# A change to a kernel

A Trainium2 kernel in raw Bass. Each change is traced through the code before it is run; then its result is given, and at the end why.

## The inputs

The reference program's inputs, by name, type and shape:

~~~text
x: float32 [16, 100, 256]
ctx_768: float32 [16, 361, 192]
mask_BxS2_bk0: bool [16, 361]
g_xattn: float32 [4]
g_ffn: float32 [4]
L0_xattn_ln_x_g: float32 [192]
L0_xattn_ln_x_b: float32 [192]
L0_xattn_ln_l_g: float32 [256]
L0_xattn_ln_l_b: float32 [256]
L0_xattn_qn_g: float32 [64]
L0_xattn_kn_g: float32 [64]
L0_xattn_Wq: float32 [256, 256]
L0_xattn_Wkv: float32 [512, 192]
L0_xattn_Wlkv: float32 [512, 256]
L0_xattn_Wo: float32 [256, 256]
L0_xattn_bo: float32 [256]
L0_ffn_router_w: float32 [256, 8]
L0_ffn_router_b: float32 [8]
L0_ffn_w1: float32 [8, 256, 2048]
L0_ffn_b1: float32 [8, 2048]
L0_ffn_w2: float32 [8, 1024, 256]
L0_ffn_b2: float32 [8, 256]
L1_xattn_Wq: float32 [256, 512]
L1_xattn_Wk: float32 [192, 512]
L1_xattn_Wv: float32 [192, 512]
L1_xattn_Wo: float32 [512, 256]
L1_xattn_bo: float32 [256]
L1_ffn_Ws1: float32 [256, 128]
L1_ffn_Ws2: float32 [128, 256]
L1_ffn_W1: float32 [8, 256, 128]
L1_ffn_W2: float32 [8, 128, 256]
L1_ffn_Wr: float32 [256, 8]
L2_xattn_Wq: float32 [256, 256]
L2_xattn_Wk: float32 [256, 192]
L2_xattn_Wv: float32 [256, 192]
L2_xattn_Wo: float32 [256, 256]
L2_xattn_bo: float32 [256]
L2_ffn_gate_w: float32 [8, 256]
L2_ffn_weight: float32 [8, 256, 256]
L3_xattn_ln1_g: float32 [256]
L3_xattn_ln1_b: float32 [256]
L3_xattn_ln2_g: float32 [192]
L3_xattn_ln2_b: float32 [192]
L3_xattn_Wq: float32 [256, 256]
L3_xattn_bq: float32 [256]
L3_xattn_Wk: float32 [192, 256]
L3_xattn_bk: float32 [256]
L3_xattn_Wv: float32 [192, 256]
L3_xattn_bv: float32 [256]
L3_xattn_Wo: float32 [256, 256]
L3_xattn_bo: float32 [256]
L3_ffn_slot_init: float32 [64, 256]
L3_ffn_w1: float32 [512, 128]
L3_ffn_b1: float32 [128]
L3_ffn_w2: float32 [128, 64]
L3_ffn_b2: float32 [64]
L3_ffn_tau: float32 [1]
L3_ffn_Wih: float32 [768, 256]
L3_ffn_Whh: float32 [768, 256]
L3_ffn_bih: float32 [768]
L3_ffn_bhh: float32 [768]
L3_ffn_wq: float32 [256, 64]
L3_ffn_bq: float32 [64]
L3_ffn_wk: float32 [256, 64]
L3_ffn_bk: float32 [64]
L3_ffn_wv: float32 [256, 256]
L3_ffn_bv: float32 [256]
L3_ffn_ln_g: float32 [256]
L3_ffn_ln_b: float32 [256]
L3_ffn_wvp: float32 [256, 256]
L3_ffn_bvp: float32 [256]
L3_ffn_wo: float32 [256, 256]
L3_ffn_bo: float32 [256]
~~~

## The kernel

This version passes the check below. Parts that the changes do not touch are left out, as marked.

~~~python
from contextlib import ExitStack
import concourse.bass as bass
from concourse import mybir
ALU = mybir.AluOpType
ACT = mybir.ActivationFunctionType
F32 = mybir.dt.float32
U8 = mybir.dt.uint8
U32 = mybir.dt.uint32
I32 = mybir.dt.int32
AXX = mybir.AxisListType.X
B, T, D = 16, 100, 256
NC, DC = 361, 192
P = 128
# ... lines 14 to 16 left out
HALF = DC // 2
CW = (HALF, HALF)
# ... lines 19 to 31 left out
STEPS = tuple(sum(len(g) for g in gs) for gs in GROUPS)
# ... lines 33 to 37 left out
E1, HID1 = 8, 128
E2 = 8
NS, TOPS, DQ = 64, 8, 64
BY_CHUNK = (4, 3, 0, 1, 2)
# ... lines 42 to 48 stand in the diff
    def __getattr__(self, name):
        return self.by_name[name]
def signals(nc, ctx, phase, names):
    return Named(**{n: ctx.enter_context(nc.semaphore(f"{phase}_{n}")) for n in names.split()})
class Signal:
    def __init__(self, sem, before):
        self.sem, self.before = sem, before
def raised_by_attention(L):
    H, own_ctx = HEADS[L], L in (0, 3)
    per_batch = {"ln_ctx": 10 * own_ctx, "rstd_ctx": own_ctx, "ln_x": 4 * NORMS[L], "rstd_x": NORMS[L],
                 "proj": STEPS[L], "copied": STEPS[L], "mask_row": L == 0, "qk_rms": 4 * 5 * (L == 0), "rqk": 5 * (L == 0),
                 "scores": H, "maxed": MAXES[L] * H, "exped": H, "probs_turned": H, "probs_copied": H, "pv": H,
# ... lines 61 to 63 left out
    counts.update(ctx_in0=16 * B, ctx_in1=16 * B, mask_in0=8 * B * (L == 0), mask_in1=8 * B * (L == 0), cleared=1)
    return counts
def two_follow(t, more):
    return more and not (isinstance(t, int) and t == B - 2)
def wait_for(eng, signal, count):
    if isinstance(count, int) and count <= 0:
        return
    eng.wait_ge(signal.sem, signal.before + count)
def apart(eng):
    eng.nop(nofuse=True)
def wait_count(eng, sem, count):
    if isinstance(count, int) and count <= 0:
        return
    eng.wait_ge(sem, count)
def pipelined(eng, prepare, attend, finish, n=B):
    prepare(0, 0)
    attend(0, 0, True)
    attend(1, 1, True)
    with eng.Fori(1, n // 2 - 1) as i:
        attend(2 * i, 0, True)
        attend(2 * i + 1, 1, True)
    attend(n - 2, 0, True)
    attend(n - 1, 1, False)
    finish(n - 1, 1)
# ... lines 88 to 93 left out
def flamingo_kernel(nc, a, out):
    ctx = ExitStack()
    with ctx:
        def sb(name, shape, dt=F32):
            return ctx.enter_context(nc.sbuf_tensor(name, shape, dt))
        def ps(name, shape):
            return ctx.enter_context(nc.psum_tensor(name, shape, F32))
        X = sb("X", [P, B, D])
        ident = sb("ident", [P, P])
        gates = sb("gates", [P, 8])
        x_st6 = sb("x_st6", [P, B, 6])
        neg_half = sb("neg_half", [P, 32])
        work = sb("work", [P, WORK])
        bank = [ps(f"bank{i}", [P, 512]) for i in range(8)]
# ... lines 108 to 124 left out
        def resident(phase, name, chunks, parts=P):
# ... lines 126 to 134 left out
        def column(phase, name, chunks=1):
# ... lines 136 to 169 left out
        ones = sb("ones", [P, P])
        zeros = sb("zeros", [P, D])
        iota = row(1, "iota")
        ew0 = resident(1, "F0_router_w", 2)
        eb0 = row(1, "F0_router_b")
        ew1 = resident(3, "F1_Wr", 2)
        up1 = resident(3, "F1_up", 2)
        down1 = resident(3, "F1_down", 1 + E1)
        ew2 = resident(5, "F2_gateT", 2)
# ... lines 179 to 181 left out
        start = signals(nc, ctx, "start", "x_loaded consts gates gates_done neg_half scaled zeros")
        loaded = [ctx.enter_context(nc.semaphore(f"weights_loaded_{p}")) for p in range(8)]
        n_loads = [0] * 8
        for p, _, _ in loads:
            n_loads[p] += 1
        ended = ctx.enter_context(nc.semaphore("phase_ended"))
        stored = ctx.enter_context(nc.semaphore("stored"))
        shared = signals(nc, ctx, "attn", " ".join(raised_by_attention(0)))
        at = []
        for L in range(4):
            before = {n: sum(raised_by_attention(k)[n] for k in range(L)) for n in raised_by_attention(0)}
            at.append(Named(**{n: Signal(sem, before[n]) for n, sem in shared.by_name.items()}))
# ... lines 194 to 202 stand in the diff
                      "attn_copied comm y_stats rstd_y y_normed y_turned y_copied values values_done mixed mixed_copied "
                      "out resid")
        area = Area()
# ... lines 206 to 226 left out
        unused_by_3 = area.at
# ... lines 228 to 234 left out
        PT_bank = (bank[2], bank[3])
        O_bank = bank[4]
# ... lines 237 to 245 stand in the diff
        IF = [area.take(2) for _ in range(2)]
        ED = [area.take(6) for _ in range(2)]
        WF = [area.take(9) for _ in range(2)]
        WB = [area.take(8) for _ in range(2)]
        mixture = area.at
        XR0 = area.take(B, D)
        OH = area.take(B, E0)
        LGA, V8A, I8A = area.take(B, E0), area.take(B, 8), area.take(B, 8, dt=U32)
# ... lines 254 to 267 left out
        TR = [area.take(D) for _ in range(2)]
        TT = [area.take(2, P) for _ in range(2)]
# ... lines 270 to 281 stand in the diff
        MEAN = area.take(2, 1)
        GH = area.take(3 * D)
        HG = [area.take(T) for _ in range(2)]
        LV = area.take(B, 8)
        pair = [Named(AL=area.take(2, NS), ALP=area.take(2, P), AS=area.take(2), AR=area.take(2),
                                ALT=area.take(T), DEN=area.take(1), SU=area.take(D), SUT=area.take(2, P),
                                at=area.at, RZ=area.take(2 * D), NN=area.take(D), S=area.take(D), ST=area.take(2, P),
# ... lines 289 to 292 left out
        LS, LR = [work[:, w.at:w.at + B * NS].rearrange("p (b n) -> p b n", b=B) for w in pair]
# ... lines 294 to 321 left out
        def end(eng):
            eng.drain().then_inc(ended, 1)
# ... lines 324 to 327 left out
        def _(sp):
# ... lines 329 to 386 left out
            def routed_experts():
# ... lines 388 to 390 left out
                def load(i, j):
# ... lines 392 to 402 left out
                    sp.dma_start(TR[j][:, :], sorted_x[bass.ds(i * P, P), :]).then_inc((s.rows_in0, s.rows_in1)[j], 16)
# ... lines 404 to 407 left out
                    sp.dma_start(B2[j][:, :], a["F0_b2"][one, :].broadcast_to([P, D])).then_inc((s.w2_in0, s.w2_in1)[j], 16)
                def store(i, j):
                    sp.wait_ge(s.y_copied, i + 1)
                    apart(sp)
                    sp.dma_start(sorted_y[bass.ds(i * P, P), :], YR[j][:, :]
# ... lines 413 to 415 left out
                with sp.Fori(1, TILES0 // 2) as i:
                    for j in range(2):
                        load(2 * i + j, j)
# ... lines 419 to 428 stand in the diff
                if p % 2 == 0:
                    attention(p // 2)
# ... lines 431 to 436 left out
            sp.dma_start(out.rearrange("b t d -> t b d"), X[0:T, :, :]).then_inc(stored, 16)
            sp.wait_ge(stored, 16)
        @block.gpsimd
        def _(pool):
            nc.gpsimd.memset(zeros[:, :], 0.0).then_inc(start.zeros, 1)
            nc.gpsimd.memset(ones[:, :], 1.0).then_inc(start.zeros, 1)
# ... lines 443 to 473 left out
            def rstd_x(s, p, last=True):
                begin(pool, p)
                pool.wait_ge(s.ln_x, B + 1)
                nc.gpsimd.tensor_tensor(Frs[0:T, :], Frs[0:T, :], neg_half[0:T, 0:B], ALU.pow).then_inc(s.rstd_x, 1)
                if last:
                    end(pool)
            def routed_experts():
                s = mx0
                rstd_x(s, 1, last=False)
                pool.wait_ge(s.places, PLACED)
                pool.wait_ge(s.zeroed, 16)
                for t in range(B):
                    nc.gpsimd.indirect_dma_start(sorted_x, bass.IndirectOffsetOnAxis(PI[0:T, t:t + 1], 0), XR0[0:T, t, :],
# ... lines 487 to 489 left out
                pool.wait_ge(s.y_stored1, 8 * TILES0)
                for t in range(B):
# ... lines 492 to 501 stand in the diff
                def one(u, k):
                    pool.wait_ge(s.y_stats, 4 * (u + 1))
# ... lines 504 to 508 left out
                end(pool)
# ... lines 510 to 515 left out
        def _(act):
            act.wait_ge(start.gates, 16)
            nc.scalar.activation(gates[:, :], gates[:, :], ACT.Tanh).then_inc(start.gates_done, 1)
# ... lines 519 to 521 left out
            def attention(L):
# ... lines 523 to 531 left out
                def step(t, j, n):
                    src = J_bank[(j * STEPS[L] + n) % 2]
                    wait_for(act, s.proj, STEPS[L] * t + n + 1)
                    if L == 3:
                        if n == 0:
                            for c in range(2):
                                ins = nc.scalar.activation(XT[j][:, c, 0:T], src[:, c * T:(c + 1) * T], ACT.Identity,
                                                           bias=x_bias[3][:, c:c + 1], scale=x_gain[3][:, c:c + 1])
                        elif n in (1, 2):
                            c, m = n - 1, CW[n - 1]
                            ins = nc.scalar.activation(CT[j][0:m, c, :], src[0:m, 0:NKP], ACT.Identity,
                                                       bias=ctx_bias[3][0:m, c:c + 1], scale=ctx_gain[3][0:m, c:c + 1])
                        elif n == 3:
                            for m in range(2):
                                ins = nc.scalar.activation(QT[j][:, m, :], src[:, m * T:(m + 1) * T], ACT.Identity,
                                                           bias=bq3s[:, m:m + 1], scale=scale)
# ... lines 548 to 590 left out
                def o_copy(t, j):
                    wait_for(act, s.o_turned, t + 1)
                    wait_for(act, s.out, t)
                    if L == 3:
                        for c in range(2):
                            m = CW[c]
                            ins = nc.scalar.activation(OT[0:m, c, :], R_bank[0:m, c * T:(c + 1) * T], ACT.Identity,
                                                       bias=ctx_bias[3][0:m, c:c + 1], scale=ctx_gain[3][0:m, c:c + 1])
# ... lines 599 to 603 left out
                def v_copy(t, j):
                    wait_for(act, s.valued, t + 1)
                    for m in range(2):
                        ins = nc.scalar.activation(OT[:, 2 + m, :], R_bank[:, m * T:(m + 1) * T], ACT.Identity,
                                                   bias=bv3[:, m:m + 1])
                    ins.then_inc(s.v_copied.sem, 1)
                def prepare(t, j):
                    for n in range(STEPS[L]):
                        step(t, j, n)
                def attend(t, j, more):
# ... lines 614 to 637 left out
                pipelined(act, prepare, attend, finish)
                end(act)
            def x_copy(s, t, j):
# ... lines 641 to 649 stand in the diff
                act.wait_ge(loaded[1], 16 * n_loads[1])
                in_turn(act, lambda t, j: x_copy(s, t, j))
                def rows_copy(i, j):
                    act.wait_ge(s.rows_turned, i + 1)
                    nc.scalar.copy(TT[j][:, :, :], bank[0][:, 0:2 * P].rearrange("p (c t) -> p c t", c=2)
                                   ).then_inc(s.rows_copied, 1)
                def tile(i, j, more):
                    for f in range(HID0 // P):
                        n = 8 * i + f
                        act.wait_ge(s.gate, n + 1)
                        wait_count(act, s.hidden, n - 1)
                        nc.scalar.activation(SG[f % 2][:, :], bank[2 + f % 2][:, 0:P], ACT.Sigmoid,
                                             bias=B1[j][:, 8 + f:9 + f]).then_inc(s.sigmoid, 1)
                    if more:
                        rows_copy(i + 1, 1 - j)
                pipelined(act, rows_copy, tile, lambda i, j: None, TILES0)
                end(act)
# ... lines 667 to 706 stand in the diff
                begin(act, 7)
                act.wait_ge(s.w_in, 16 * len(slot_loads))
                def prepare(t, j):
                    x_copy(s, t, j)
                def attend(t, j, more):
                    act.wait_ge(s.hidden, t + 1)
                    if isinstance(t, int) and t == 0:
                        act.wait_ge(s.consts, 9)
                    nc.scalar.activation(HG[j][:, :], bank[1 + j][:, 0:T], ACT.Gelu, bias=Sb1[:, 0:1]).then_inc(s.gelu, 1)
                    if more:
                        prepare(t + 1, 1 - j)
                pipelined(act, prepare, attend, lambda t, j: None)
                def weights(u, k):
# ... lines 720 to 723 left out
                    ins.then_inc(s.exped, 1)
# ... lines 725 to 772 left out
        def _(dve):
# ... lines 774 to 776 left out
            def attention(L):
# ... lines 778 to 929 left out
                def prepare(t, j):
                    norms(0, 0)
                    norms(1, 1)
                    if L == 0:
                        mask_row(0, 0)
                        mask_row(1, 1)
                        for part in rms_parts:
                            part(0, 0)
                def attend(t, j, more):
# ... lines 939 to 958 left out
                pipelined(dve, prepare, attend, residual)
                end(dve)
            def x_stats(s, L):
                wait_for(dve, at[L].x_stats, B)
                for t in range(B):
                    nc.vector.bn_aggr(Fmv[0:T, t, :], x_st6[0:T, t, :]).then_inc(s.ln_x, 1)
                dve.wait_ge(s.ln_x, B)
                nc.vector.tensor_scalar(Frs[0:T, :], Fmv[0:T, :, 1], LN_EPS, None, ALU.add).then_inc(s.ln_x, 1)
                dve.wait_ge(s.rstd_x, 1)
            def x_norm(s, t, j):
                wait_count(dve, s.x_turned, t - 1)
# ... lines 970 to 997 stand in the diff
                dve.wait_ge(loaded[1], 16 * n_loads[1])
                x_stats(s, 0)
                def prepare(t, j):
                    x_norm(s, t, j)
                    dve.wait_ge(s.ln_x, B + 1 + t + 1)
                    nc.vector.tensor_copy(XR0[0:T, bass.ds(t, 1), :].rearrange("p o d -> p (o d)"), FX[j][0:T, :]
                                          ).then_inc(s.xr_copied, 1)
                def attend(t, j, more):
                    if more:
                        prepare(t + 1, 1 - j)
                    dve.wait_ge(s.logits, t + 1)
                    nc.vector.tensor_tensor(LGA[0:T, bass.ds(t, 1), :].rearrange("p o e -> p (o e)"), bank[1][0:T, 0:E0],
                                            eb0[0:T, :], ALU.add).then_inc(s.route, 1)
# ... lines 1011 to 1015 left out
                for t in range(B):
                    nc.vector.max_index(I8A[0:T, t, :], V8A[0:T, t, :], LGA[0:T, t, :]).then_inc(s.route, 1)
# ... lines 1018 to 1068 left out
                nc.vector.tensor_tensor(PLACE[0:T, :, :], PLACE[0:T, :, :], OH[0:T, :, :], ALU.mult).then_inc(s.places, 1)
# ... lines 1070 to 1074 left out
                def tile(i, j):
                    for f in range(HID0 // P):
# ... lines 1077 to 1081 left out
                        nc.vector.scalar_tensor_tensor(AC[:, f, :], bank[4 + f % 2][:, 0:P], B1[j][:, f:f + 1],
                                                       SG[f % 2][:, :], ALU.add, ALU.mult).then_inc(s.hidden, 1)
# ... lines 1084 to 1088 left out
                nc.vector.scalar_tensor_tensor(X[0:T, :, :], XR0[0:T, :, :], gates[0:T, 4:5], X[0:T, :, :], ALU.mult, ALU.add
                                               ).then_inc(s.resid, 1)
                end(dve)
# ... lines 1092 to 1197 stand in the diff
                begin(dve, 7)
                x_stats(s, 3)
                for k in range(2):
# ... lines 1201 to 1206 left out
                nc.vector.tensor_scalar(TAU[:, 1:2], TAU[:, 0:1], -1.0, None, ALU.mult).then_inc(s.consts, 1)
                dve.wait_ge(s.consts, 3)
                nc.vector.tensor_scalar(MEAN[:, :, :], MEAN[:, :, :], 1.0 / NS, None, ALU.mult).then_inc(s.consts, 1)
# ... lines 1210 to 1213 left out
                nc.vector.reciprocal(TAU[:, 0:1], TAU[:, 1:2]).then_inc(s.consts, 1)
# ... lines 1215 to 1221 left out
                def prepare(t, j):
                    wait_count(dve, s.picked, 2 * (t - 1))
                    x_norm(s, t, j)
                def attend(t, j, more):
                    if more:
                        prepare(t + 1, 1 - j)
                    dve.wait_ge(s.ln_x, B + 1 + t + 1)
                    nc.vector.tensor_copy(XS[0:T, bass.ds(t, 1), 0:D].rearrange("p o d -> p (o d)"), FX[j][0:T, :]
                                          ).then_inc(s.picked, 1)
                    dve.wait_ge(s.logits, t + 1)
                    nc.vector.tensor_tensor(LS[0:T, bass.ds(t, 1), :].rearrange("p o n -> p (o n)"), bank[3][0:T, 0:NS],
                                            Sb2[0:T, :], ALU.add).then_inc(s.picked, 1)
# ... lines 1234 to 1331 left out
                def residual(u, k):
                    dve.wait_ge(s.out, u + 1)
                    r = pair[k].RZ[0:T, :].rearrange("p (m d) -> p m d", m=2)
                    nc.vector.tensor_tensor(r, bank[4 * k + 2][0:T, :].rearrange("p (m d) -> p m d", m=2),
                                            Sbo[0:T, :].rearrange("p (o d) -> p o d", o=1).broadcast_to([T, 2, D]), ALU.add
                                            ).then_inc(s.resid, 1)
                    dve.wait_ge(s.resid, 2 * u + 1)
                    xt = X[0:T, bass.ds(2 * u, 2), :]
                    nc.vector.scalar_tensor_tensor(xt, r, gates[0:T, 7:8], xt, ALU.mult, ALU.add).then_inc(s.resid, 1)
# ... lines 1341 to 1352 left out
        def _(pe):
# ... lines 1354 to 1375 left out
                    def x_turn():
                        wait_for(pe, s.ln_x, 4 * NORMS[L] * (t + 1))
                        src = XN2[j] if NORMS[L] == 2 else XN[j]
                        for c in range(2):
                            ins = tr(dst[:, c * T:(c + 1) * T], src[0:T, c * P:(c + 1) * P], ident[0:T, 0:T])
                        return ins
# ... lines 1382 to 1503 left out
                def prepare(t, j):
                    for n in range(STEPS[L]):
                        step(t, j, n)
# ... lines 1507 to 1541 left out
            def x_turn(s, t, j):
                pe.wait_ge(s.ln_x, B + 1 + t + 1)
                wait_count(pe, s.x_copied, t)
                for c in range(2):
                    ins = nc.tensor.transpose(bank[0][:, c * T:(c + 1) * T], FX[j][0:T, c * P:(c + 1) * P], ident[0:T, 0:T])
                ins.then_inc(s.x_turned, 1)
            def logits(s, w, n_route, t, j):
                pe.wait_ge(s.x_copied, t + 1)
                wait_count(pe, s.route, n_route * (t - 1) + 1)
                for c in range(2):
                    ins = nc.tensor.matmul(bank[1][0:T, 0:8], FXT[j][:, c, :], w[:, c, :], start=(c == 0), stop=(c == 1))
                ins.then_inc(s.logits, 1)
            def routed_experts():
# ... lines 1555 to 1557 left out
                def attend(t, j, more):
                    pe.wait_ge(s.x_copied, t + 1)
                    if more:
                        x_turn(s, t + 1, 1 - j)
                    logits(s, ew0, 1, t, j)
# ... lines 1563 to 1575 left out
                def tile(i, j, more):
# ... lines 1577 to 1589 left out
                    pe.wait_ge(s.hidden, 8 * (i + 1))
# ... lines 1591 to 1593 left out
                        ins = nc.tensor.matmul(bank[6 + j][:, 0:D], AC[:, f, :], W2[j][:, f, :],
                                               start=(f == 0), stop=(f == HID0 // P - 1))
# ... lines 1596 to 1675 stand in the diff
                begin(pe, 7)
                pe.wait_ge(s.w_in, 16 * len(slot_loads))
# ... lines 1678 to 1686 left out
                def prepare(t, j):
                    x_turn(s, t, j)
                def attend(t, j, more):
                    pe.wait_ge(s.x_copied, t + 1)
# ... lines 1691 to 1693 left out
                    ins.then_inc(s.hidden, 1)
# ... lines 1695 to 1700 left out
                def turn(src, k):
                    for c in range(2):
                        ins = tr(bank[4 * k][:, c * P:(c + 1) * P], src[:, c * P:(c + 1) * P], ident[:, :])
                    return ins
# ... lines 1705 to 1839 left out
~~~

## The check

Each version is built for the chip and then run in the instruction-level simulator with its race detector on. The run must end, and the outputs must be finite and agree with the reference within bounds. A version can fail by a data race, a semaphore race, a deadlock, NaN or inf, wrong values, a read of memory that it has not written, or a refusal by the build. The simulator fills memory that was never written with NaN and refuses most reads of bytes that still belong to an earlier tile.

## Change 1, to the kernel above

~~~diff
--- before.py
+++ after.py
@@ -42,7 +42,22 @@
 SQUARES_AT = (0, 3, 6, 11, 15)
 PHASES = 8
 PLACED = 29
-WORK = 24600
+WORK = 25200
+NTOK = B * T
+TILES = -(-NTOK // P)
+GROUP = 4 * T
+Y_BANKS = 4
+FIRST_TILES = 3
+ROUTE_EXP1 = 1 + 2 * TILES + 1
+ROUTE_EXP2 = (1 + 2 * FIRST_TILES + 1, 1 + 3 * FIRST_TILES + 2 + 9 + 2 * (TILES - FIRST_TILES) + 1)
+def tile_rows(i):
+    return min(P, NTOK - i * P)
+def pieces(i):
+    lo, hi = i * P, i * P + tile_rows(i)
+    return [(b, max(lo, b * T) - b * T, min(hi, (b + 1) * T) - b * T, max(lo, b * T) - lo)
+            for b in range(lo // T, -(-hi // T))]
+def moved_by(i):
+    return 16 * sum(len(pieces(k)) for k in range(i % 2, i + 1, 2))
 class Named:
     def __init__(self, **by_name):
         self.by_name = by_name
@@ -194,9 +209,9 @@
         mx0 = signals(nc, ctx, "routed", "ln_x rstd_x x_turned x_copied logits route "
                       "xr_copied ranks places zeroed scattered rows_in0 rows_in1 w1_in0 w1_in1 w2_in0 w2_in1 rows_turned rows_copied value gate sigmoid hidden out "
                       "y_copied y_stored0 y_stored1 gathered resid")
-        mx1 = signals(nc, ctx, "squared", "ln_x rstd_x x_turned x_copied logits route exped ones hidden relu squared masked "
-                      "h_turned h_copied out resid")
-        mx2 = signals(nc, ctx, "linear", "ln_x rstd_x x_turned x_copied logits route exped out combined resid")
+        mx1 = signals(nc, ctx, "squared", "ln_x rstd_x x_turned x_copied logits route exped hidden relu squared out combined "
+                      "moved0 moved1 resid")
+        mx2 = signals(nc, ctx, "linear", "ln_x rstd_x x_turned x_copied logits route exped out combined moved0 moved1 resid")
         mx3 = signals(nc, ctx, "slots", "w_in consts const_sums ln_x rstd_x x_turned x_copied hidden gelu logits picked "
                       "exped alpha sums alpha_turned alpha_copied pooled pooled_turned pooled_copied gru_in rz_in rz_tanh "
                       "rz_done n_tanh slots_new s_turned s_copied qkv qk_copied v_done attn masked attn_exped attn_turned "
@@ -237,9 +252,10 @@
         R_bank = bank[5]
         J_bank = (bank[6], bank[7])
         area = Area()
+        Fmv, Frs = area.take(B, 2), area.take(B)
+        normed = area.at
         FX = [area.take(D) for _ in range(2)]
         FXT = [area.take(2, T) for _ in range(2)]
-        Fmv, Frs = area.take(B, 2), area.take(B)
         LG = [area.take(8) for _ in range(2)]
         V8 = [area.take(8) for _ in range(2)]
         I8 = [area.take(8, dt=U32) for _ in range(2)]
@@ -270,12 +286,15 @@
         SG = [area.take(P) for _ in range(2)]
         AC = area.take(HID0 // P, P)
         YR = [area.take(D) for _ in range(2)]
-        area.at = mixture
-        RL = [area.take(3 * HID1) for _ in range(3)]
-        SQ = [area.take(3 * HID1) for _ in range(3)]
-        HT = [area.take(3, T) for _ in range(3)]
-        area.at = mixture
-        ACC = area.take(D)
+        area.at = normed
+        GX = [area.take(D) for _ in range(4)]
+        GXT = area.take(2, NTOK)
+        GLG, GV8, GI8 = area.take(TILES, 8), area.take(TILES, 8), area.take(TILES, 8, dt=U32)
+        GIF, GED, GW, GWB = area.take(TILES, 2), area.take(5, TILES), area.take(TILES, 8), area.take(TILES, 8)
+        ACC = [area.take(D) for _ in range(2)]
+        YB = area.take(B, D)
+        RL = [area.take(GROUP) for _ in range(2)]
+        HS = area.take(1 + E1, NTOK)
         area.at = mixture
         XS = area.take(B, D + 1)
         ML = area.take(B, NS)
@@ -419,10 +438,18 @@
                         store(2 * i + j - 2, j)
                 store(TILES0 - 2, 0)
                 store(TILES0 - 1, 1)
+            def move_rows(s, chunks):
+                for i in range(TILES):
+                    sp.wait_ge(s.combined, chunks * (i + 1))
+                    for b, lo, hi, at_row in pieces(i):
+                        sp.dma_start(YB[lo:hi, b, :], ACC[i % 2][at_row:at_row + hi - lo, :]
+                                     ).then_inc((s.moved0, s.moved1)[i % 2], 16)
             def squared_experts():
                 begin(sp, 3)
+                move_rows(mx1, 1 + E1)
             def linear_experts():
                 begin(sp, 5)
+                move_rows(mx2, E2)
             def slot_mixer():
                 begin(sp, 7)
             for p in range(PHASES):
@@ -492,10 +519,18 @@
                     nc.gpsimd.indirect_dma_start(XR0[0:T, t, :], None, sorted_y,
                                                  bass.IndirectOffsetOnAxis(PI[0:T, t:t + 1], 0)).then_inc(s.gathered, 16)
                 end(pool)
+            def add_rows(s):
+                for b in range(B):
+                    for i in range(b * T // P, ((b + 1) * T - 1) // P + 1):
+                        pool.wait_ge((s.moved0, s.moved1)[i % 2], moved_by(i))
+                    nc.gpsimd.tensor_tensor(X[0:T, b, :], X[0:T, b, :], YB[0:T, b, :], ALU.add).then_inc(s.resid, 1)
+                end(pool)
             def squared_experts():
-                rstd_x(mx1, 3)
+                rstd_x(mx1, 3, last=False)
+                add_rows(mx1)
             def linear_experts():
-                rstd_x(mx2, 5)
+                rstd_x(mx2, 5, last=False)
+                add_rows(mx2)
             def slot_mixer():
                 s = mx3
                 rstd_x(s, 7, last=False)
@@ -641,9 +676,13 @@
                 act.wait_ge(s.x_turned, t + 1)
                 nc.scalar.copy(FXT[j][:, :, :], bank[0][:, 0:2 * T].rearrange("p (c t) -> p c t", c=2)
                                ).then_inc(s.x_copied, 1)
-            def exp_difference(s, n_route, t, j):
-                act.wait_ge(s.route, n_route * t + 4)
-                nc.scalar.activation(ED[j][0:T, 1:2], ED[j][0:T, 0:1], ACT.Exp).then_inc(s.exped, 1)
+            def pair_copy(s, u):
+                act.wait_ge(s.x_turned, u + 1)
+                nc.scalar.copy(GXT[:, :, 2 * T * u:2 * T * (u + 1)].rearrange("p c (m t) -> p m c t", m=2),
+                               bank[u % 2][:, 0:4 * T].rearrange("p (m c t) -> p m c t", m=2, c=2)).then_inc(s.x_copied, 1)
+            def exp_difference(s, n, lo, hi):
+                act.wait_ge(s.route, n)
+                nc.scalar.activation(GED[:, 1, lo:hi], GED[:, 0, lo:hi], ACT.Exp).then_inc(s.exped, 1)
             def routed_experts():
                 s = mx0
                 begin(act, 1)
@@ -667,40 +706,34 @@
             def squared_experts():
                 s = mx1
                 begin(act, 3)
-                def hidden(t, j, g):
-                    act.wait_ge(s.hidden, 3 * t + g + 1)
-                    nc.scalar.activation(RL[g][0:T, :], bank[2 + g][0:T, 0:3 * HID1], ACT.Relu).then_inc(s.relu, 1)
-                    act.wait_ge(s.relu, 3 * t + g + 1)
-                    nc.scalar.square(SQ[g][0:T, :], RL[g][0:T, :]).then_inc(s.squared, 1)
-                def prepare(t, j):
-                    x_copy(s, 0, 0)
-                    x_copy(s, 1, 1)
-                    exp_difference(s, 9, 0, 0)
-                    for g in range(3):
-                        hidden(0, 0, g)
-                def attend(t, j, more):
-                    if more:
-                        exp_difference(s, 9, t + 1, 1 - j)
-                    for g in range(3):
-                        if g == 2 and two_follow(t, more):
-                            x_copy(s, t + 2, j)
-                        if more:
-                            hidden(t + 1, 1 - j, g)
-                pipelined(act, prepare, attend, lambda t, j: None)
+                def hidden(g, c):
+                    n = (1 + E1) * g + c
+                    act.wait_ge(s.hidden, n + 1)
+                    wait_count(act, s.squared, n - 1)
+                    nc.scalar.activation(RL[n % 2][:, :], bank[n % 3][:, 0:GROUP], ACT.Relu).then_inc(s.relu, 1)
+                def squares(g, c):
+                    n = (1 + E1) * g + c
+                    act.wait_ge(s.relu, n + 1)
+                    nc.scalar.square(HS[:, c, g * GROUP:(g + 1) * GROUP], RL[n % 2][:, :]).then_inc(s.squared, 1)
+                for u in range(B // 2):
+                    pair_copy(s, u)
+                for g in range(B // 4):
+                    for c in range(1 + E1):
+                        hidden(g, c)
+                        if g + c > 0:
+                            squares(*divmod((1 + E1) * g + c - 1, 1 + E1))
+                        if g == 0 and c == 3:
+                            exp_difference(s, ROUTE_EXP1, 0, TILES)
+                squares(B // 4 - 1, E1)
                 end(act)
             def linear_experts():
                 s = mx2
                 begin(act, 5)
-                def prepare(t, j):
-                    x_copy(s, 0, 0)
-                    x_copy(s, 1, 1)
-                    exp_difference(s, 11, 0, 0)
-                def attend(t, j, more):
-                    if more:
-                        exp_difference(s, 11, t + 1, 1 - j)
-                    if two_follow(t, more):
-                        x_copy(s, t + 2, j)
-                pipelined(act, prepare, attend, lambda t, j: None)
+                for u in range(B // 2):
+                    pair_copy(s, u)
+                    if u == 1:
+                        exp_difference(s, ROUTE_EXP2[0], 0, FIRST_TILES)
+                exp_difference(s, ROUTE_EXP2[1], FIRST_TILES, TILES)
                 end(act)
             def slot_mixer():
                 s = mx3
@@ -970,28 +1003,41 @@
                 nc.vector.tensor_scalar(FX[j][0:T, :], X[0:T, bass.ds(t, 1), :].rearrange("p o d -> p (o d)"),
                                         Fmv[0:T, bass.ds(t, 1), 0:1].rearrange("p o n -> p (o n)"),
                                         Frs[0:T, bass.ds(t, 1)], ALU.subtract, ALU.mult).then_inc(s.ln_x, 1)
-            def choose(s, n, t, j, bias=None):
-                b = n * t
-                dve.wait_ge(s.logits, t + 1)
-                if bias is None:
-                    nc.vector.tensor_copy(LG[j][0:T, :], bank[1][0:T, 0:8]).then_inc(s.route, 1)
-                else:
-                    nc.vector.tensor_tensor(LG[j][0:T, :], bank[1][0:T, 0:8], bias[0:T, :], ALU.add).then_inc(s.route, 1)
-                dve.wait_ge(s.route, b + 1)
-                apart(dve)
-                nc.vector.max(V8[j][0:T, :], LG[j][0:T, :]).then_inc(s.route, 1)
-                dve.wait_ge(s.route, b + 2)
-                apart(dve)
-                nc.vector.max_index(I8[j][0:T, :], V8[j][0:T, :], LG[j][0:T, :]).then_inc(s.route, 1)
-                nc.vector.tensor_tensor(ED[j][0:T, 0:1], V8[j][0:T, 1:2], V8[j][0:T, 0:1], ALU.subtract).then_inc(s.route, 1)
-                dve.wait_ge(s.route, b + 3)
-                nc.vector.tensor_copy(IF[j][0:T, :], I8[j][0:T, 0:2]).then_inc(s.route, 1)
-            def first_weight(s, n, t, j):
-                dve.wait_ge(s.exped, t + 1)
-                nc.vector.tensor_scalar(ED[j][0:T, 2:3], ED[j][0:T, 1:2], 1.0, None, ALU.add).then_inc(s.route, 1)
-                dve.wait_ge(s.route, n * t + 6)
-                nc.vector.reciprocal(ED[j][0:T, 3:4], ED[j][0:T, 2:3]).then_inc(s.route, 1)
-                dve.wait_ge(s.route, n * t + 7)
+            def pair_norm(s, t):
+                wait_count(dve, s.x_turned, t // 2 - 1)
+                nc.vector.tensor_scalar(GX[t % 4][0:T, :], X[0:T, t, :], Fmv[0:T, t, 0:1], Frs[0:T, t:t + 1],
+                                        ALU.subtract, ALU.mult).then_inc(s.ln_x, 1)
+            def choose(s, n, lo, hi):
+                m = hi - lo
+                dve.wait_ge(s.logits, hi)
+                for i in range(lo, hi):
+                    k = tile_rows(i)
+                    nc.vector.tensor_copy(GLG[0:k, i, :], bank[7][0:k, 8 * i:8 * i + 8]).then_inc(s.route, 1)
+                dve.wait_ge(s.route, n + m)
+                for i in range(lo, hi):
+                    nc.vector.max(GV8[:, i, :], GLG[:, i, :]).then_inc(s.route, 1)
+                dve.wait_ge(s.route, n + 2 * m)
+                nc.vector.tensor_tensor(GED[:, 0, lo:hi], GV8[:, lo:hi, 1], GV8[:, lo:hi, 0], ALU.subtract).then_inc(s.route, 1)
+                for i in range(lo, hi):
+                    nc.vector.max_index(GI8[:, i, :], GV8[:, i, :], GLG[:, i, :]).then_inc(s.route, 1)
+                dve.wait_ge(s.route, n + 3 * m + 1)
+                nc.vector.tensor_copy(GIF[:, lo:hi, :], GI8[:, lo:hi, 0:2]).then_inc(s.route, 1)
+                return n + 3 * m + 2
+            def first_weight(s, n, k, lo, hi):
+                dve.wait_ge(s.exped, k)
+                nc.vector.tensor_scalar(GED[:, 2, lo:hi], GED[:, 1, lo:hi], 1.0, None, ALU.add).then_inc(s.route, 1)
+                dve.wait_ge(s.route, n + 1)
+                nc.vector.reciprocal(GED[:, 3, lo:hi], GED[:, 2, lo:hi]).then_inc(s.route, 1)
+                dve.wait_ge(s.route, n + 2)
+                return n + 2
+            def one_hot(out, which, lo, hi):
+                m = hi - lo
+                return nc.vector.tensor_tensor(out[:, lo:hi, :], iota[:, :].rearrange("p (o e) -> p o e", o=1).broadcast_to([P, m, 8]),
+                                               GIF[:, lo:hi, which:which + 1].broadcast_to([P, m, 8]), ALU.is_equal)
+            def weighted(out, w, lo, hi):
+                m = hi - lo
+                return nc.vector.tensor_tensor(out[:, lo:hi, :], out[:, lo:hi, :],
+                                               w.rearrange("p (m o) -> p m o", o=1).broadcast_to([P, m, 8]), ALU.mult)
             def routed_experts():
                 s = mx0
                 begin(dve, 1)
@@ -1092,106 +1138,83 @@
             def squared_experts():
                 s = mx1
                 begin(dve, 3)
-                for j in range(2):
-                    nc.vector.memset(WF[j][0:T, 0:1], 1.0).then_inc(s.ones, 1)
+                nc.vector.memset(GLG[:, TILES - 1, :], 0.0).then_inc(s.route, 1)
                 dve.wait_ge(loaded[3], 16 * n_loads[3])
                 dve.wait_ge(loaded[1], 16 * n_loads[1])
-                dve.wait_ge(s.ones, 2)
+                dve.wait_ge(s.route, 1)
                 x_stats(s, 1)
-                def route(t, j):
-                    first_weight(s, 9, t, j)
-                    nc.vector.tensor_scalar(ED[j][0:T, 4:5], ED[j][0:T, 3:4], 1.0, None, ALU.is_ge).then_inc(s.route, 1)
-                    dve.wait_ge(s.route, 9 * t + 8)
-                    nc.vector.tensor_scalar(WF[j][0:T, 1:9], iota[0:T, :], IF[j][0:T, 0:1], ED[j][0:T, 4:5],
-                                            ALU.is_equal, ALU.mult).then_inc(s.route, 1)
-                    dve.wait_ge(s.route, 9 * t + 9)
-                def mask(t, j, g):
-                    dve.wait_ge(s.squared, 3 * t + g + 1)
-                    v = SQ[g][0:T, :].rearrange("p (e n) -> p e n", e=3)
-                    w = WF[j][0:T, 3 * g:3 * g + 3].rearrange("p (e o) -> p e o", o=1).broadcast_to([T, 3, HID1])
-                    nc.vector.tensor_tensor(v, v, w, ALU.mult).then_inc(s.masked, 1)
-                def h_copy(t, j, g):
-                    dve.wait_ge(s.h_turned, 3 * t + g + 1)
-                    nc.vector.tensor_copy(HT[g][:, :, :], bank[5 + (3 * j + g) % 2][:, 0:3 * T].rearrange("p (c t) -> p c t", c=3)
-                                          ).then_inc(s.h_copied, 1)
-                def residual(t, j):
-                    dve.wait_ge(s.out, t + 1)
-                    xt = X[0:T, bass.ds(t, 1), :].rearrange("p o d -> p (o d)")
-                    nc.vector.scalar_tensor_tensor(xt, bank[7][0:T, 0:D], gates[0:T, 5:6], xt, ALU.mult, ALU.add
-                                                   ).then_inc(s.resid, 1)
-                def prepare(t, j):
-                    x_norm(s, 0, 0)
-                    x_norm(s, 1, 1)
-                    choose(s, 9, t, j)
-                    route(t, j)
-                    for g in range(3):
-                        mask(t, j, g)
-                def attend(t, j, more):
-                    h_copy(t, j, 0)
-                    if more:
-                        choose(s, 9, t + 1, 1 - j)
-                    h_copy(t, j, 1)
-                    if more:
-                        route(t + 1, 1 - j)
-                    h_copy(t, j, 2)
-                    if more:
-                        mask(t + 1, 1 - j, 0)
-                    residual(t, j)
-                    if two_follow(t, more):
-                        x_norm(s, t + 2, j)
-                    if more:
-                        mask(t + 1, 1 - j, 1)
-                        mask(t + 1, 1 - j, 2)
-                pipelined(dve, prepare, attend, lambda t, j: None)
+                for t in range(B):
+                    pair_norm(s, t)
+                n = choose(s, 1, 0, TILES)
+                assert n == ROUTE_EXP1 + TILES + 1
+                n = first_weight(s, n, 1, 0, TILES)
+                nc.vector.tensor_scalar(GED[:, 4, :], GED[:, 3, :], 1.0, None, ALU.is_ge).then_inc(s.route, 1)
+                one_hot(GW, 0, 0, TILES).then_inc(s.route, 1)
+                dve.wait_ge(s.route, n + 2)
+                nc.vector.tensor_scalar(GED[:, 4, :], GED[:, 4, :], gates[:, 5:6], None, ALU.mult).then_inc(s.route, 1)
+                dve.wait_ge(s.route, n + 3)
+                weighted(GW, GED[:, 4, :], 0, TILES).then_inc(s.route, 1)
+                dve.wait_ge(s.route, n + 4)
+                for i in range(TILES):
+                    k, acc = tile_rows(i), ACC[i % 2]
+                    for c in range(1 + E1):
+                        q, done = 5 * i + c // 2, (1 + E1) * i + c
+                        y = bank[3 + q % Y_BANKS][0:k, (c % 2) * D:(c % 2 + 1) * D]
+                        dve.wait_ge(s.out, (1 + E1) * i + min(c // 2 * 2 + 2, 1 + E1))
+                        if c == 0:
+                            if i >= 2:
+                                dve.wait_ge((s.moved0, s.moved1)[i % 2], moved_by(i - 2))
+                            nc.vector.tensor_scalar(acc[0:k, :], y, gates[0:k, 5:6], None, ALU.mult).then_inc(s.combined, 1)
+                        else:
+                            dve.wait_ge(s.combined, done)
+                            nc.vector.scalar_tensor_tensor(acc[0:k, :], y, GW[0:k, i, c - 1:c], acc[0:k, :], ALU.mult, ALU.add
+                                                           ).then_inc(s.combined, 1)
                 end(dve)
             def linear_experts():
                 s = mx2
                 begin(dve, 5)
+                nc.vector.memset(GLG[:, TILES - 1, :], 0.0).then_inc(s.route, 1)
                 dve.wait_ge(loaded[5], 16 * n_loads[5])
                 dve.wait_ge(loaded[1], 16 * n_loads[1])
+                dve.wait_ge(s.route, 1)
                 x_stats(s, 2)
-                def route(t, j):
-                    first_weight(s, 11, t, j)
-                    nc.vector.tensor_tensor(ED[j][0:T, 4:5], ED[j][0:T, 1:2], ED[j][0:T, 3:4], ALU.mult).then_inc(s.route, 1)
-                    nc.vector.tensor_scalar(WF[j][0:T, 0:8], iota[0:T, :], IF[j][0:T, 0:1], ED[j][0:T, 3:4],
-                                            ALU.is_equal, ALU.mult).then_inc(s.route, 1)
-                    dve.wait_ge(s.route, 11 * t + 8)
-                    nc.vector.tensor_scalar(WB[j][0:T, :], iota[0:T, :], IF[j][0:T, 1:2], ED[j][0:T, 4:5],
-                                            ALU.is_equal, ALU.mult).then_inc(s.route, 1)
-                    dve.wait_ge(s.route, 11 * t + 10)
-                    nc.vector.tensor_tensor(WF[j][0:T, 0:8], WF[j][0:T, 0:8], WB[j][0:T, :], ALU.add).then_inc(s.route, 1)
-                    dve.wait_ge(s.route, 11 * t + 11)
-                def combine(t, j, g):
-                    dve.wait_ge(s.out, 4 * t + g + 1)
-                    for k in range(2):
-                        e = 2 * g + k
-                        y, w = bank[2 + g][0:T, k * D:(k + 1) * D], WF[j][0:T, e:e + 1]
+                for t in range(8):
+                    pair_norm(s, t)
+                def route(n, k, lo, hi):
+                    n = choose(s, n, lo, hi)
+                    assert n == ROUTE_EXP2[k - 1] + hi - lo + 1
+                    one_hot(GW, 0, lo, hi).then_inc(s.route, 1)
+                    one_hot(GWB, 1, lo, hi).then_inc(s.route, 1)
+                    n = first_weight(s, n + 2, k, lo, hi)
+                    nc.vector.tensor_scalar(GED[:, 3, lo:hi], GED[:, 3, lo:hi], gates[:, 6:7], None, ALU.mult).then_inc(s.route, 1)
+                    dve.wait_ge(s.route, n + 1)
+                    nc.vector.tensor_tensor(GED[:, 4, lo:hi], GED[:, 1, lo:hi], GED[:, 3, lo:hi], ALU.mult).then_inc(s.route, 1)
+                    weighted(GW, GED[:, 3, lo:hi], lo, hi).then_inc(s.route, 1)
+                    dve.wait_ge(s.route, n + 2)
+                    weighted(GWB, GED[:, 4, lo:hi], lo, hi).then_inc(s.route, 1)
+                    dve.wait_ge(s.route, n + 4)
+                    nc.vector.tensor_tensor(GW[:, lo:hi, :], GW[:, lo:hi, :], GWB[:, lo:hi, :], ALU.add).then_inc(s.route, 1)
+                    dve.wait_ge(s.route, n + 5)
+                    return n + 5
+                n = route(1, 1, 0, FIRST_TILES)
+                for t in range(8, B):
+                    pair_norm(s, t)
+                for i in range(TILES):
+                    k, acc = tile_rows(i), ACC[i % 2]
+                    if i == 1:
+                        n = route(n, 2, FIRST_TILES, TILES)
+                    for e in range(E2):
+                        q, done = 4 * i + e // 2, E2 * i + e
+                        y = bank[3 + q % Y_BANKS][0:k, (e % 2) * D:(e % 2 + 1) * D]
+                        dve.wait_ge(s.out, q + 1)
                         if e == 0:
-                            wait_count(dve, s.resid, t)
-                            nc.vector.tensor_scalar(ACC[0:T, :], y, w, None, ALU.mult).then_inc(s.combined, 1)
+                            if i >= 2:
+                                dve.wait_ge((s.moved0, s.moved1)[i % 2], moved_by(i - 2))
+                            nc.vector.tensor_scalar(acc[0:k, :], y, GW[0:k, i, 0:1], None, ALU.mult).then_inc(s.combined, 1)
                         else:
-                            dve.wait_ge(s.combined, 8 * t + e)
-                            nc.vector.scalar_tensor_tensor(ACC[0:T, :], y, w, ACC[0:T, :], ALU.mult, ALU.add
+                            dve.wait_ge(s.combined, done)
+                            nc.vector.scalar_tensor_tensor(acc[0:k, :], y, GW[0:k, i, e:e + 1], acc[0:k, :], ALU.mult, ALU.add
                                                            ).then_inc(s.combined, 1)
-                def prepare(t, j):
-                    x_norm(s, 0, 0)
-                    x_norm(s, 1, 1)
-                    choose(s, 11, t, j)
-                    route(t, j)
-                def attend(t, j, more):
-                    if more:
-                        choose(s, 11, t + 1, 1 - j)
-                    if two_follow(t, more):
-                        x_norm(s, t + 2, j)
-                    for g in range(4):
-                        combine(t, j, g)
-                        if g == 1 and more:
-                            route(t + 1, 1 - j)
-                    dve.wait_ge(s.combined, 8 * (t + 1))
-                    xt = X[0:T, bass.ds(t, 1), :].rearrange("p o d -> p (o d)")
-                    nc.vector.scalar_tensor_tensor(xt, ACC[0:T, :], gates[0:T, 6:7], xt, ALU.mult, ALU.add
-                                                   ).then_inc(s.resid, 1)
-                pipelined(dve, prepare, attend, lambda t, j: None)
                 end(dve)
             def slot_mixer():
                 s = mx3
@@ -1596,80 +1619,92 @@
                     ins.then_inc(s.out, 1)
                 pipelined(pe, rows_turn, tile, lambda i, j: None, TILES0)
                 end(pe)
+            def pair_turn(s, u):
+                wait_count(pe, s.x_copied, u - 1)
+                for m in range(2):
+                    pe.wait_ge(s.ln_x, B + 1 + 2 * u + m + 1)
+                    for c in range(2):
+                        ins = nc.tensor.transpose(bank[u % 2][:, (2 * m + c) * T:(2 * m + c + 1) * T],
+                                                  GX[(2 * u + m) % 4][0:T, c * P:(c + 1) * P], ident[0:T, 0:T])
+                ins.then_inc(s.x_turned, 1)
+            def turned(i):
+                return -(-(i * P + tile_rows(i)) // (2 * T))
+            def tile_logits(s, w, i):
+                pe.wait_ge(s.x_copied, turned(i))
+                k = tile_rows(i)
+                for c in range(2):
+                    ins = nc.tensor.matmul(bank[7][0:k, 8 * i:8 * i + 8], GXT[:, c, i * P:i * P + k], w[:, c, :],
+                                           start=(c == 0), stop=(c == 1))
+                ins.then_inc(s.logits, 1)
             def squared_experts():
                 s = mx1
                 begin(pe, 3)
                 pe.wait_ge(loaded[3], 16 * n_loads[3])
-                def hidden(t, j, g):
-                    wait_count(pe, s.relu, 3 * (t - 1) + g + 1)
-                    for c in range(2):
-                        ins = nc.tensor.matmul(bank[2 + g][0:T, 0:3 * HID1], FXT[j][:, c, :],
-                                               up1[:, c, 3 * HID1 * g:3 * HID1 * (g + 1)], start=(c == 0), stop=(c == 1))
+                def hidden(g, c):
+                    n = (1 + E1) * g + c
+                    if n == 0:
+                        pe.wait_ge(s.x_copied, B // 2)
+                    if n >= 3:
+                        pe.wait_ge(s.relu, n - 2)
+                    for k in range(2):
+                        ins = nc.tensor.matmul(bank[n % 3][:, 0:GROUP], up1[:, k, c * HID1:(c + 1) * HID1],
+                                               GXT[:, k, g * GROUP:(g + 1) * GROUP], start=(k == 0), stop=(k == 1))
                     ins.then_inc(s.hidden, 1)
-                def turn(t, j, g):
-                    pe.wait_ge(s.masked, 3 * t + g + 1)
-                    wait_count(pe, s.h_copied, 3 * t + g - 1)
-                    for k in range(3):
-                        ins = nc.tensor.transpose(bank[5 + (3 * j + g) % 2][:, k * T:(k + 1) * T],
-                                                  SQ[g][0:T, k * HID1:(k + 1) * HID1], ident[0:T, 0:T])
-                    ins.then_inc(s.h_turned, 1)
-                def down(t, j, g):
-                    pe.wait_ge(s.h_copied, 3 * t + g + 1)
-                    if g == 0:
-                        wait_count(pe, s.resid, t)
-                    for k in range(3):
-                        ins = nc.tensor.matmul(bank[7][0:T, 0:D], HT[g][:, k, :], down1[:, 3 * g + k, :],
-                                               start=(g == 0 and k == 0), stop=(g == 2 and k == 2))
-                    if g == 2:
-                        ins.then_inc(s.out, 1)
-                def prepare(t, j):
-                    x_turn(s, 0, 0)
-                    x_turn(s, 1, 1)
-                    logits(s, ew1, 9, t, j)
-                    for g in range(3):
-                        hidden(t, j, g)
-                def attend(t, j, more):
-                    turn(t, j, 0)
-                    if more:
-                        logits(s, ew1, 9, t + 1, 1 - j)
-                    turn(t, j, 1)
-                    down(t, j, 0)
-                    down(t, j, 1)
-                    turn(t, j, 2)
-                    if more:
-                        hidden(t + 1, 1 - j, 0)
-                    down(t, j, 2)
-                    if more:
-                        hidden(t + 1, 1 - j, 1)
-                    if two_follow(t, more):
-                        x_turn(s, t + 2, j)
-                    if more:
-                        hidden(t + 1, 1 - j, 2)
-                pipelined(pe, prepare, attend, lambda t, j: None)
+                def down(i):
+                    k = tile_rows(i)
+                    for c in range(1 + E1):
+                        q = 5 * i + c // 2
+                        if c == 0:
+                            last = (i * P + k - 1) // GROUP
+                            pe.wait_ge(s.squared, (1 + E1) * (last + 1))
+                        if c % 2 == 0 and q >= Y_BANKS:
+                            before = q - Y_BANKS
+                            pe.wait_ge(s.combined, (1 + E1) * (before // 5) + min(2 * (before % 5) + 2, 1 + E1))
+                        nc.tensor.matmul(bank[3 + q % Y_BANKS][0:k, (c % 2) * D:(c % 2 + 1) * D], HS[:, c, i * P:i * P + k],
+                                         down1[:, c, :], start=True, stop=True).then_inc(s.out, 1)
+                for u in range(B // 2):
+                    pair_turn(s, u)
+                for i in range(TILES):
+                    tile_logits(s, ew1, i)
+                tiles = 0
+                for g in range(B // 4):
+                    for c in range(1 + E1):
+                        hidden(g, c)
+                        if g > 0 and c % 3 == 2:
+                            down(tiles)
+                            tiles += 1
+                for i in range(tiles, TILES):
+                    down(i)
                 end(pe)
             def linear_experts():
                 s = mx2
                 begin(pe, 5)
                 pe.wait_ge(loaded[5], 16 * n_loads[5])
-                def experts(t, j, g):
-                    wait_count(pe, s.combined, 8 * (t - 1) + 2 * g + 2)
+                def experts(i, g):
+                    q, k = 4 * i + g, tile_rows(i)
+                    if q >= Y_BANKS:
+                        pe.wait_ge(s.combined, 2 * (q - Y_BANKS) + 2)
                     for c in range(2):
-                        ins = nc.tensor.matmul(bank[2 + g][0:T, :], FXT[j][:, c, :],
+                        ins = nc.tensor.matmul(bank[3 + q % Y_BANKS][0:k, :], GXT[:, c, i * P:i * P + k],
                                                lin2[:, c, 2 * g:2 * g + 2, :].rearrange("p e n -> p (e n)"),
                                                start=(c == 0), stop=(c == 1))
                     ins.then_inc(s.out, 1)
-                def prepare(t, j):
-                    x_turn(s, 0, 0)
-                    x_turn(s, 1, 1)
-                    logits(s, ew2, 11, t, j)
-                def attend(t, j, more):
-                    if more:
-                        logits(s, ew2, 11, t + 1, 1 - j)
+                for u in range(2):
+                    pair_turn(s, u)
+                for i in range(FIRST_TILES):
+                    tile_logits(s, ew2, i)
+                for u in range(2, 4):
+                    pair_turn(s, u)
+                for g in range(4):
+                    experts(0, g)
+                for u in range(4, B // 2):
+                    pair_turn(s, u)
+                pe.wait_ge(s.route, 1 + FIRST_TILES)
+                for i in range(FIRST_TILES, TILES):
+                    tile_logits(s, ew2, i)
+                for i in range(1, TILES):
                     for g in range(4):
-                        experts(t, j, g)
-                    if two_follow(t, more):
-                        x_turn(s, t + 2, j)
-                pipelined(pe, prepare, attend, lambda t, j: None)
+                        experts(i, g)
                 end(pe)
             def slot_mixer():
                 s = mx3
~~~

### Trace

1. The hunks, in order.
 - Constants: NTOK=1600, TILES=13, GROUP=400; ROUTE_EXP1=28; ROUTE_EXP2=(8, 42); WORK goes from 24600 to 25200.
 - Signals: mx1 loses ones, masked, h_turned and h_copied and gains combined, moved0 and moved1. mx2 gains moved0 and moved1.
 - Area: Fmv and Frs move to the front. New buffers start at `normed`: GX, GXT, GLG, GV8, GI8, GIF, GED, GW, GWB, ACC, YB, RL, HS.
 - SP: `move_rows` copies ACC to YB by DMA.
 - Pool: `add_rows` adds YB into X and then ends the phase.
 - ACT: `pair_copy`, a batched `exp_difference`, and new hidden and square code.
 - DVE: `pair_norm`, batched `choose`, `first_weight`, `one_hot`, `weighted`, and the combines.
 - PE: `pair_turn` (banks 0, 1), `tile_logits` (bank 7), `hidden` (banks 0-2), `down` and `experts` (banks 3-6).

2. Space. Words: Fmv and Frs 48; GX 1024 → 1072; GXT 3200 → 4272; GLG, GV8, GI8 312 → 4584; GIF 26, GED 65, GW and GWB 208 → 4883; ACC 512 → 5395; YB 4096 → 9491; RL 800 → 10291; HS 14400 → 24691. This fits 25200. Growth is 2400 bytes per partition; the SBUF total cannot be formed. `mixture` stays where it was, because the moved Fmv and Frs still precede it. The semaphore count changes by -1 and +2.

3. Phase 3, turns. `pair_norm` writes GX[t % 4] after `wait_count(dve, s.x_turned, t // 2 - 1)`. At t=4 that is 1, so pair 0 (slots 0, 1) has been read. At t=15 it is 6, and pair 5 held slots 2, 3. `pair_turn` waits for x_copied ≥ u-1 before reusing bank u%2: u=2 waits for 1, u=7 for 6. ln_x is 16+1 after `x_stats`, then one per t, matching `B + 1 + 2 * u + m + 1`. `pair_copy` has three free dims on both sides, 400 columns of one bank. Closed.

4. Phase 3, logits and routing. The memset makes route 1, and `dve.wait_ge(s.route, 1)` orders it before the 64-row copy of tile 12, so all 128 rows of GLG are written. `choose(s, 1, 0, 13)`: copies to 14, maxes to 27, subtraction 28, indices to 41, GIF copy 42. ACT waits for 28. The returned n is 42 and the assert gives 28+14=42. Is GIF complete when `one_hot(GW, 0, 0, TILES)` reads it? `first_weight` first waits for route n+1=43 and then 44, so the 42nd increment has arrived. `weighted` waits for 47 (one_hot is 46), and the combines follow `n + 4`=48. Closed.
 - `iota[:, :]` now needs all 128 rows, where `iota[0:T, :]` was read before. The body of `row` is left out, so its loaded height is not visible.

5. Phase 3, hidden and squares. PE at n=3 waits for relu 1 before reusing bank 0; at n=35 for relu 33. Hidden n=0 waits for x_copied 8, so banks 0 and 1 are free. ACT hidden n waits for squared n-1, which is square n-2, the last reader of RL[n%2]; that square is issued before it. `down(0)` at g=1, c=2 waits for squared 9; square 8 follows ACT's hidden 9, whose PE matmul is already issued. g=2 needs 18 for tiles 3-5, g=3 needs 27 for tiles 6-8, and the rest need 36. No cycle.

6. Phase 3, output banks. `down` uses q=5i+c//2. At q=4 (i=0, c=8) the bank is 3 again, and combined ≥ 2 means both halves of q=0 were read. DVE waits for both halves of a bank through `min(c // 2 * 2 + 2, 1 + E1)`, so PE does not write a bank while DVE reads it. Each matmul has start and stop both set, so clearing the other half's bits changes no data.

7. Moves. Two or more DMAs share moved0. Can tile i+2's DMAs help meet `moved_by(i)`? They follow combined of tile i+2, whose first DVE write waited for moved_by(i). The Trainium skill's warning about DMAs in flight on one semaphore is therefore met, because the waited count is the whole issued total. Pool waits for every tile that overlaps batch b before adding. SP does not raise `ended`; Pool still raises it once, after its adds.

8. Phase 5, counts. Memset 1. DVE norms t=0..7, where t=7 needs x_turned 2, which PE gives first. PE logits for tiles 0-2 need x_copied 2. `route(1, 1, 0, 3)`: copies 2-4, maxes 5-7, subtraction 8, indices 9-11, GIF copy 12. ACT waits for 8 after copying pair 1, so there is no cycle. PE's second logits wait for route 4, after the three reads of bank 7. The second route starts at n=21: 21+20+1=42, matching ROUTE_EXP2[1].

9. Phase 5, one-hot. Does the read of GIF follow its write? In `choose` the last lines are `dve.wait_ge(s.route, n + 3 * m + 1)` (11), then `nc.vector.tensor_copy(GIF[:, lo:hi, :], GI8[:, lo:hi, 0:2]).then_inc(s.route, 1)` (12), then `return`. The next DVE instruction is `one_hot(GW, 0, lo, hi)`, which reads `GIF[:, lo:hi, which:which + 1]`, and then `one_hot(GWB, 1, lo, hi)`. Between them stands only a Python assert. Nothing waits for route 12. The wait in `first_weight`, which served phase 3, comes only after both one_hots here.
 - Could one engine's queue order suffice? The Trainium skill on VectorE says the drain between its instructions does not make a same-engine read-after-write safe and that a semaphore is needed; stale tails of just-written tiles were measured. The first one_hot directly follows its producer. The removed code had the wait: IF was read only after `first_weight` had waited for route counts past the IF copy.
 - The second call repeats this with GIF tiles 3-12, count 53 written and no wait for 53.

10. Rest of `route`. GED 3 is scaled after first_weight's wait; GED 4 and `weighted(GW)` follow n+1; `weighted(GWB)` follows n+2; the sum follows n+4; the combines follow n+5. `experts` at q=4 waits for combined 2 before bank 3. All closed.

11. Weighing. Phase 3 closes apart from the unseen `row`. Phase 5 holds an unordered write and read of GIF on VectorE, present on every schedule because no wait exists at all. The values may well come out right in a sequential simulation, but a race detector that tracks same-engine completion reports the pair. The forecast is a data race on GIF between the index copy and the first one_hot in `linear_experts`.

Verdict before the run: it fails with a data race (chance of passing: 9 in 100).

### Result

The version failed with a data race.

~~~text
RaceCondition: Single-core race (core 0)
READ(work) without proper synchronization with prior op WRITE(work) which is DVE instruction #2196, but this READ is only synchronized with DVE instructions through #2195.
Prior Instruction I-5765 : DVE TensorCopy wait:S[linear_route]>=11 out=[dt.float32@work_set+4584:[[25200, 128], [1, 6]]] in=[dt.uint32@work_set+4480:[[25200, 128], [8, 3], [1, 2]]]  update:S[linear_route]++1
Current Instruction I-5766 : DVE TensorTensor out=[dt.float32@work_set+4675:[[25200, 128], [1, 24]]] in=[dt.float32@iota_set:[[8, 128], [0, 3], [1, 8]], dt.float32@work_set+4584:[[25200, 128], [2, 3], [0, 8]]] op=AluOpType.is_equal  update:S[linear_route]++1
~~~

## Trying a fix

Step 9 found it: DVE I-5765 writes GIF at word 4584 after `linear_route` 11, and I-5766, the first `one_hot`, reads it without count 12. A wait on the `n` returned by `choose` supplies it for both calls; phase 3 already waits in `first_weight`.

~~~diff
--- before.py
+++ after.py
@@ -1184,4 +1184,5 @@
                     n = choose(s, n, lo, hi)
                     assert n == ROUTE_EXP2[k - 1] + hi - lo + 1
+                    dve.wait_ge(s.route, n)
                     one_hot(GW, 0, lo, hi).then_inc(s.route, 1)
                     one_hot(GWB, 1, lo, hi).then_inc(s.route, 1)
~~~

The wait is for 12 in the first call and 53 in the second, each the increment of the GIF copy just issued, so it orders both one-hots and cannot deadlock. No count or space total moves, and the assert still holds. The later waits in `route` recount cleanly. The remaining risk is a second fault hidden later in phase 5, in its combines or moves, though phase 3 uses the same move scheme. Chance of passing: 88 in 100.

The patched version passed the check.

The run confirms that the added wait ends the reported race, and that no later fault stops the check; the patched version was not run on a chip. The patch cures the fault for both calls of `route`. It holds VectorE only for a copy whose result the next instruction reads, and gives up no part of the change. The printed code shows no other place to mend.

## Why change 1 failed

The deciding rule is from the Trainium skill's VectorE page: the drain between VectorE instructions does not make a same-engine read-after-write safe; a semaphore wait between the two does, and no instruction stands between these two. The page reports stale reads of a just-written tail on trn2.

Before the change, `first_weight` ran ahead of the instructions that read `IF`, and its waits covered the index copy. With six columns per partition written immediately before, a chip could take wrong expert indices; that was not run.

The trace in hindsight. Step 9 decided it, and it holds, with its counts 11, 12 and 53.

Step 4 left the height of `iota` open because the body of `row` is omitted. The message shows an operand of 128 partitions, and the patched version passes, so that doubt is settled for the simulator. Step 2 could not form the SBUF total; the version was built, which settles space.

Step 7's conclusion holds, but its reason, that the waited count is the whole issued total, is false for Pool's waits: tile i+2's DMAs may already be issued when Pool waits for `moved_by(i)`. Their increments still come after all those that the wait counts, because the first VectorE write to that `ACC` waited for the same count, so the wait is safe. Step 11's remark that values may come out right in a sequential simulation was not tested.

To carry over. When per-item work is batched and its steps reordered, check that each VectorE write of a helper is awaited before a later VectorE instruction reads it, in every caller, since a wait inside a later helper protects only callers that run it first.
